# A change to a kernel

A Trainium2 kernel in Tile. Each change is traced through the code before it is run; then its result is given, and at the end why.

## The inputs

From the reference program:

~~~python
kernel_name = 'mk_flamingo_gated_d2_seqx_r2_5f9576'
~~~

The reference program's inputs, by name, type and shape:

~~~text
x: float32 [8, 100, 512]
ctx_1024: float32 [8, 722, 512]
mask_BxS2_ik0: int32 [8, 722]
g_xattn: float32 [2]
g_ffn: float32 [2]
L0_xattn_Wq: float32 [512, 512]
L0_xattn_bq: float32 [512]
L0_xattn_Wk: float32 [512, 512]
L0_xattn_bk: float32 [512]
L0_xattn_Wv: float32 [512, 512]
L0_xattn_bv: float32 [512]
L0_ffn_w1_w: float32 [2048, 512]
L0_ffn_w1_s: float32 [2048]
L0_ffn_w2_w: float32 [2048, 512]
L0_ffn_w2_s: float32 [2048]
L0_ffn_h1_w: float32 [2048, 2048]
L0_ffn_h1_s: float32 [2048]
L0_ffn_h2_w: float32 [2048, 2048]
L0_ffn_h2_s: float32 [2048]
L0_ffn_w3_w: float32 [512, 2048]
L0_ffn_w3_s: float32 [512]
L1_xattn_Wq: float32 [512, 512]
L1_xattn_bq: float32 [512]
L1_xattn_Wk: float32 [512, 512]
L1_xattn_bk: float32 [512]
L1_xattn_Wv: float32 [512, 512]
L1_xattn_bv: float32 [512]
L1_xattn_Wo: float32 [512, 512]
L1_xattn_bo: float32 [512]
L1_ffn_w_gate: float32 [2048, 512]
L1_ffn_w_up: float32 [2048, 512]
L1_ffn_w_down: float32 [512, 2048]
~~~

## The kernel

This version passes the check below. Parts that the changes do not touch are left out, as marked.

~~~python
import math
from contextlib import ExitStack
import concourse.bass as bass
import concourse.tile as tile
from concourse import mybir
from concourse._compat import with_exitstack
from concourse.masks import make_identity
F32 = mybir.dt.float32
F32R = mybir.dt.float32r
BF16 = mybir.dt.bfloat16
FP8 = mybir.dt.float8e4
I32 = mybir.dt.int32
U16 = mybir.dt.uint16
AF = mybir.ActivationFunctionType
ALU = mybir.AluOpType
AX = mybir.AxisListType
PSUM = bass.MemoryType.PSUM
ET = mybir.EngineType
ORDERED = {ET.PE, ET.DVE, ET.Activation, ET.Pool, ET.SP}
B, S, D = 8, 100, 512
SK = 722
H, W = 16, 32
T = B * S
P = 128
KC = D // P
HID = 2048
HC = HID // P
HALF = SK // 2
NK = 6
PARTS = ([(0, 384), (384, 338)], [(0, 362), (362, 360)])
SPLIT_PARTS = [(0, 242), (242, 240), (482, 240)]
KEYS = (
# ... lines 33 to 35 left out
TH, BH = T // 2, B // 2
EPS = 1e-5
MASK_C = 10000.0
MAGIC = 12582912.0
LOWEST = -3.0e38
HIGH = 1.0 - 2.0**-13
LEAP = 4096.0
BY_TANH = range(B - 3)
MM = 1.0 / 600
def flow(tc: tile.TileContext, a: dict, out: bass.AP, verdict):
    nc = tc.nc
    short = verdict is not None
    top = ExitStack()
    top.enter_context(tc.manual_schedule(engines=ORDERED))
    def pool(es, name, bufs=1, side="left", **kw):
        name = name if short else name + "_all"
        return es.enter_context(
            tc.tile_pool(name=name, bufs=bufs, side=side, reuse_waits="tile", **kw)
        )
    const = pool(top, "const")
    small = pool(top, "small", 4)
    rows = pool(top, "rows", 2)
    kv_even = pool(top, "kv_even")
    wts = pool(top, "wts")
    xts = pool(top, "xts")
    ps_sc = pool(top, "ps_sc", 4, space=PSUM)
    ps_p = pool(top, "ps_p", 2, space=PSUM)
    ps_t = pool(top, "ps_t", 2, space=PSUM)
    rooms = {}
    def load(name, shape, tag, home=const, src=None):
        t = home.tile(shape, F32, tag=tag, name=tag)
        nc.sync.dma_start(t, a[name] if src is None else src)
        return t
    def room(shape, name, dtype=F32):
        return wts.tile(shape, dtype, tag="w", name=name, bufs=3)
    def more_room(shape, name, dtype=F32):
        return rooms["more"].tile(shape, dtype, tag="w", name=name)
    def half_room(shape, name, dtype=F32):
        return wts.tile(shape, dtype, tag="half", name=name, bufs=2)
    def weights(src, shape, name):
        t = room(shape, name)
        nc.sync.dma_start(t, src)
        return t
    def in_halves(src, name):
        chunks = []
        for h in range(2):
            t = half_room([P, KC // 2, D], name)
            nc.sync.dma_start(t, src[:, h * KC // 2 : (h + 1) * KC // 2, :])
            chunks += [t[:, c, :] for c in range(KC // 2)]
        return chunks
    def four(tag, dtype=F32):
        return [xts.tile([P, TH], dtype, tag=f"{tag}{c}", name=f"{tag}{c}") for c in range(KC)]
    state = {"fill": iter(()), "owed": 0.0, "pace": 1.0, "spare": iter(())}
    def take(us):
        state["owed"] += us * state["pace"]
        while state["owed"] > 0:
            spent = next(state["fill"], None)
            if spent is None:
                state["owed"] = 0.0
                return
            state["owed"] -= spent
    def refill(made, pace=1.0):
        state["fill"] = made
        state["pace"] = pace
        state["owed"] = 0.0
    mv = const.tile([S, B, 2], F32, tag="mv", name="mv")
    def ln_stats(b):
        st = small.tile([S, 6], F32, tag="st", name="st")
        nc.vector.bn_stats(st, x[:, b, :])
        nc.vector.bn_aggr(mv[:, b, :], st)
    def ln_root(b0, b1, by_scalar=False):
        n = b1 - b0
        v = small.tile([S, n], F32, tag="ln_v", name="ln_v")
        nc.vector.tensor_scalar_add(v, mv[:, b0:b1, 1], EPS)
        r = small.tile([S, n], F32, tag="ln_r", name="ln_r")
        if by_scalar:
            nc.scalar.activation(r, v, AF.Sqrt)
            nc.vector.reciprocal(r, r)
        else:
            nc.gpsimd.tensor_tensor(r, v, root[:, :n], ALU.pow)
        return v, r
    def ln_rstd(v, r):
        n = v.shape[1]
        u = small.tile([S, n], F32, tag="ln_u", name="ln_u")
        nc.vector.tensor_mul(u, r, r)
        nc.vector.tensor_mul(u, u, v)
        nc.vector.tensor_scalar(u, u, -0.5, 1.5, ALU.mult, ALU.add)
        rstd = small.tile([S, n], F32, tag="ln_rstd", name="ln_rstd")
        nc.vector.tensor_mul(rstd, r, u)
        return rstd
    def ln_apply(dst, b, rstd):
        nc.vector.tensor_scalar(dst, x[:, b, :], mv[:, b, 0:1], rstd, ALU.subtract, ALU.mult)
    def ln_turned(h, by_scalar):
        rstd = ln_rstd(*ln_root(h * BH, (h + 1) * BH, by_scalar))
        def normal(i):
            xn = rows.tile([S, D], F32, tag="row", name="xn")
            ln_apply(xn, h * BH + i, rstd[:, i : i + 1])
            return xn
        xn = normal(0)
        yield None, None
        for i in range(BH):
            pt = ps_t.tile([P, KC, S], F32, tag="pst", name="ps_xn")
# ... lines 138 to 143 left out
    def load_ctx(i, part, beside=None):
        k0, kn = PARTS[i // B][part]
        t = rooms["ctx"].tile([P, KC, PARTS[0][0][1]], F32, tag="ctxT", name=f"ctxT{i}_{part}")
        if beside is None:
            nc.sync.dma_start(t[:, :, :kn], a["ctxT"][i % B][:, :, k0 : k0 + kn])
        else:
            for c in range(KC):
                nc.sync.dma_start(beside[0][:, c, :], beside[1][:, c, :])
                nc.sync.dma_start(t[:, c, :kn], a["ctxT"][i % B][:, c, k0 : k0 + kn])
        ctx_tiles[i, part] = t
    def split_ctx(i, part, idle=False):
        k0, kn = SPLIT_PARTS[part]
        sets = [
            rooms["ctx"].tile([P, KC, SPLIT_PARTS[0][1]], F32R, tag=t, name=t, bufs=2)
# ... lines 158 to 160 left out
        for half in range(2):
            cs = slice(half * KC // 2, (half + 1) * KC // 2)
            raw = rooms["ctx"].tile([P, KC // 2, SPLIT_PARTS[0][1]], F32, tag="ctx_raw", name="ctx_raw")
# ... lines 164 to 175 left out
        ctx_tiles[i, part] = sets
    def split_weights(src, rooms3, name, by_vector=True):
        raws = []
        for half in range(2):
            raw = half_room([P, KC // 2, D], name)
            nc.sync.dma_start(raw, src[:, half * KC // 2 : (half + 1) * KC // 2, :])
            raws.append(raw)
        sets = []
        yield sets
        halves = [slice(half * KC // 2, (half + 1) * KC // 2) for half in range(2)]
        sets += [home([P, KC, D], f"{name}_{t}", F32R) for home, t in zip(rooms3, "gm")]
        g, m = sets
        for cs, raw in zip(halves, raws):
# ... lines 189 to 217 left out
    def projections(i, wk, wv, bk, more):
        home = rooms["kv_odd"] if i % 2 else kv_even
        layer = i // B
        kT = home.tile([P, KC, SK], F32, tag="kT", name=f"kT{i}")
        v = [home.tile([P, NK, D // 2], F32, tag=f"v{h}", name=f"v{h}_{i}") for h in range(2)]
        if more and not layer:
            load_ctx(i + 1, 0)
        def make_split():
            for part, (k0, kn) in enumerate(SPLIT_PARTS):
# ... lines 227 to 231 left out
                for oc in range(KC):
                    ps = ps_p.tile([P, 512], F32, tag="ps", name="ps_k")
# ... lines 234 to 243 left out
                for half in range(2):
                    cols = slice(half * 256, (half + 1) * 256)
                    for kc, (r0, rn) in enumerate(KEYS[1]):
                        if not k0 <= r0 < k0 + kn:
                            continue
                        ps = ps_p.tile([P, 512], F32, tag="ps", name="ps_v")
# ... lines 250 to 257 left out
        def make():
            for part, (k0, kn) in enumerate(PARTS[layer]):
# ... lines 260 to 266 left out
                for oc, c in order:
                    if c == 0:
                        sums[oc] = home.tile([P, 512], F32, tag=tag, name="ps_k")
# ... lines 270 to 285 left out
                for kc, (r0, rn) in enumerate(KEYS[layer]):
                    if not k0 <= r0 < k0 + kn:
                        continue
                    ps = ps_p.tile([P, 512], F32, tag="ps", name="ps_v")
# ... lines 290 to 304 left out
    def queries(h, wq, bq, xT, dst, by_scalar=False):
# ... lines 306 to 313 left out
        for oc in range(KC):
            ps = ps_t.tile([P, 512], F32, tag="pst", name="ps_q")
# ... lines 316 to 327 left out
    def turned_room():
        return [
            rooms["pT"].tile([P, TH], F32, tag="pT", name="xT", bufs=6) for _ in range(KC)
        ]
    def attention(layer, kv, follow, qT, bias_of, between, beyond, wo, bv, bo, pick):
        gate = tg[:S, layer : layer + 1]
        def scores(b, oc, h, kT, bias, ps, m2):
            cols = slice(h * HALF, (h + 1) * HALF)
            q0 = b % BH * S
            sc = []
            for j in range(4):
                rs = slice(j * W, (j + 1) * W)
                t = ps_sc.tile([P, 512], F32, tag="sc", name="sc")
                nc.tensor.matmul(
                    t[:S, :HALF],
                    qT[b // BH][oc][rs, q0 : q0 + S],
                    kT[rs, oc, cols],
                    start=True,
                    stop=True,
                )
                sc.append(t)
            for j in range(4):
                nc.vector.tensor_tensor_reduce(
                    ps[j][:, cols],
                    sc[j][:S, :HALF],
                    bias[:, cols],
                    1.0,
                    LOWEST,
                    ALU.add,
                    ALU.max,
                    m2[:, j, h : h + 1],
                )
        def exponents(oc, ps, m2, sums):
            negm = small.tile([S, 4], F32, tag="negm", name="negm")
            nc.vector.reduce_max(negm, m2, axis=AX.X, negate=True)
            yield
            for j in range(4):
# ... lines 365 to 372 left out
        def turn(ps, c, vector):
            k0, kn = KEYS[layer][c]
            bank = ps_t.tile([P, 512], F32, tag="pst", name="ps_pT")
            pt = bank[:, : 4 * S].rearrange("p (j s) -> p j s", j=4)
            for j in range(4):
                nc.tensor.transpose(pt[:kn, j, :], ps[j][:, k0 : k0 + kn], ident[:S, :S])
            sb = rooms["pT"].tile([P, 4, S], F32, tag="pT", name="pT", bufs=6)
            if vector and c % 2:
                nc.vector.tensor_copy(sb[:kn], pt[:kn])
            else:
                nc.scalar.copy(sb[:kn], pt[:kn])
            return sb, bank[:, 4 * S : 5 * S]
        def values(oc, v, pT, o, oT):
            for c, (k0, kn) in enumerate(KEYS[layer]):
                for j in range(4):
                    cols = slice((4 * oc % 8 + j) * W, (4 * oc % 8 + j + 1) * W)
                    nc.tensor.matmul(
                        o[j * W : (j + 1) * W, :],
                        v[oc // 2][:kn, c, cols],
                        pT[c][:kn, j, :],
                        start=(c == 0),
                        stop=(c == NK - 1),
                    )
            nc.vector.tensor_copy(oT[:, oc, :], o)
        def finish(b, oT, sums):
            rinv = small.tile([S, H], F32, tag="rinv", name="rinv")
            nc.vector.reciprocal(rinv, sums)
            yield
            if wo is None:
                pt = ps_t.tile([P, 512], F32, tag="pst", name="ps_ob")
# ... lines 403 to 405 left out
                t = rows.tile([S, D], F32, tag="row", name="t")
# ... lines 407 to 409 left out
                    rinv.unsqueeze(2).to_broadcast([S, H, W]),
                    ALU.mult,
                )
                nc.vector.tensor_add(t, t, bv)
            else:
                pr = ps_t.tile([P, 512], F32, tag="pst", name="ps_rT")
                nc.tensor.transpose(pr[:H, :S], rinv, ident[:S, :S])
                yield
                rT = small.tile([H, S], F32, tag="rT", name="rT")
                nc.vector.tensor_copy(rT, pr[:H, :S])
                yield
                pt = ps_t.tile([P, KC, S], F32, tag="pst", name="ps_r")
                for c in range(KC):
                    nc.tensor.matmul(pt[:, c, :], pick[c // 2][:, c % 2, :, :], rT, start=True, stop=True)
                yield
                nc.vector.tensor_mul(oT, oT, pt)
                yield
                ps = ps_t.tile([P, 512], F32, tag="pst", name="ps_wo")
                for c in range(KC):
                    nc.tensor.matmul(
                        ps[:S, :], oT[:, c, :], wo[c], start=(c == 0), stop=(c == KC - 1)
                    )
                yield
                t = rows.tile([S, D], F32, tag="row", name="t")
                nc.vector.tensor_add(t, ps[:S, :], bo)
            yield
            nc.vector.scalar_tensor_tensor(x[:, b, :], t, gate, x[:, b, :], ALU.mult, ALU.add)
            ln_stats(b)
        held = None
        exps = ending = iter(())
        def settle():
            b0, oc0, v0, ps0, oT0, sums0 = held
            vector = layer == 0 or b0 < B - 1
            dealt = (0, 4) if vector else (0, 2, 4)
            got = []
            for c in range(NK):
                got.append(turn(ps0, c, vector))
                take(0.74)
                if c in dealt:
                    next(exps, None)
                next(state["spare"], None)
            values(oc0, v0, [g[0] for g in got], got[NK - 2][1], oT0)
            if oc0 < KC - 1:
                return iter(())
            end = finish(b0, oT0, sums0)
            next(end)
            return end
        nxt = kv
        for b in range(B):
            for _ in state["fill"]:
                pass
            kT, v = nxt[:2]
            nxt = follow(b)
            refill(nxt[2], 0.88 if layer and b < B - 1 else 1.0)
            bias = bias_of(b)
            sums = small.tile([S, H], F32, tag="sums", name="sums")
            if layer:
                oT = xts.tile([P, KC, S], F32, tag=f"xc{2 + b % 2}", name="oT")
            else:
                oT = rooms["oT"].tile([P, KC, S], F32, tag="oT", name="oT")
            for oc in range(KC):
                ps = [rooms["p"].tile([S, SK], F32, tag="p", name="p") for _ in range(4)]
                m2 = small.tile([S, 4, 2], F32, tag="m2", name="m2")
                scores(b, oc, 0, kT, bias, ps, m2)
                for i in range(5):
                    next(exps, None)
                    take(0.66)
                    if i:
                        next(ending, None)
                for _ in exps:
                    pass
                scores(b, oc, 1, kT, bias, ps, m2)
                exps = exponents(oc, ps, m2, sums)
                for _ in range(3):
                    take(0.73)
                    next(ending, None)
                for _ in ending:
                    pass
                next(exps)
                between(b, oc)
                if held is not None:
                    ending = settle()
                held = (b, oc, v, ps, oT, sums)
                beyond(b, oc)
        def last():
            for _ in exps:
                yield
            take(1.5)
            for _ in settle():
                yield
        return last()
    WT = F32R if short else F32
    COST = TH / 2400 * (1 if short else 4) + 0.016
    def block(src, shape, name):
        w = room(shape, name, WT)
        nc.gpsimd.dma_start(w, src)
        return w
    def split(two, cols, src):
        if short:
            nc.scalar.copy(two[0][:, cols], src)
            nc.vector.tensor_sub(two[1][:, cols], src, two[0][:, cols].bitcast(F32))
        else:
            nc.scalar.copy(two[0][:, cols], src)
    HI_LO = (("xa", "xc"), ("xb", "xa")) if short else (("xa",), ("xb",))
    def normalised(h, tags, by_scalar=False):
        xs = list(zip(*[four(t, WT) for t in tags]))
        for cols, pt in ln_turned(h, by_scalar):
            if pt is not None:
                for c in range(KC):
                    split(xs[c], cols, pt[:, c, :])
            yield xs
    def product(acc, w, ins):
        for c, two in enumerate(ins):
            for k, part in enumerate(two):
                nc.tensor.matmul(
                    acc[:, :TH],
                    w[:, c, :],
                    part,
                    start=(c == 0 and k == 0),
                    stop=(c == len(ins) - 1 and k == len(two) - 1),
                )
                if (c, k) < (len(ins) - 1, len(two) - 1):
                    yield COST
    def feed_forward(hf, xs, sets, work, hooks):
        everything = slice(0, TH)
        def parts(home, oc):
            tags = ("hi", "lo") if short else ("hi",)
            return [
                home(oc).tile([P, TH], WT, tag=f"{t}{oc}", name=f"{t}{oc}") for t in tags
            ]
        h = []
        for op in range(HC // 2):
            w = block(a["w12"][op], [P, 2, 2, KC, P], "w12")
            next(work[0], None)
            for j in range(2):
                oc = 2 * op + j
                acc = []
                for m in range(2):
                    acc.append(ps_sc.tile([P, 512], F32, tag="sc", name="ps_h"))
                    yield from product(acc[m], w[:, m, j, :, :], xs)
                    if m == 0:
                        g = homes[1, 0].tile([P, TH], F32, tag="g", name="g", bufs=2)
                        nc.scalar.activation(
                            g, acc[0][:, :TH], AF.Silu, scale=scales["w1_s"][:, oc : oc + 1]
                        )
                        yield COST
# ... lines 556 to 559 left out
                split(two, everything, g)
                h.append(two)
                yield COST
        for layer, m in enumerate(("h1", "h2")):
            outs = []
            for oc in range(HC):
                w = block(a[m + "_w"][oc], [P, HC, P], m)
                acc = ps_sc.tile([P, 512], F32, tag="sc", name="ps_h")
                yield from product(acc, w, h)
                g = homes[1, 0].tile([P, TH], F32, tag="g", name="g", bufs=2)
                nc.scalar.activation(
# ... lines 571 to 573 left out
                split(two, everything, g)
                outs.append(two)
                next(work[1 + layer], None)
                yield COST
            h = outs
            for _ in work[1 + layer]:
                pass
        hooks[0]()
        yT = four("xc")
        acc = [ps_sc.tile([P, 512], F32, tag="sc", name="ps_w3") for _ in range(KC)]
        for q in range(HC // KC):
            w = block(a["w3_w"][q], [P, KC, D], "w3")
            if q == HC // KC - 1:
                hooks[1]()
            for oc in range(KC):
                cols = slice(oc * P, (oc + 1) * P)
                for c in range(KC):
                    for k, part in enumerate(h[q * KC + c]):
# ... lines 592 to 596 left out
                        yield COST
                if q == HC // KC - 1:
                    nc.scalar.activation(
                        yT[oc], acc[oc][:, :TH], AF.Identity, scale=s3g[:, oc : oc + 1]
                    )
        hooks[2]()
        for i in range(BH):
            pt = ps_t.tile([P, 512], F32, tag="pst", name="ps_y")
# ... lines 605 to 613 left out
    def inspections():
        blocks = [a["w12"][i].rearrange("p a b c d -> p (a b c d)") for i in range(HC // 2)]
        blocks += [a[m][i].rearrange("p a b -> p (a b)") for m in ("h1_w", "h2_w") for i in range(HC)]
        blocks += [a["w3_w"][i].rearrange("p a b -> p (a b)") for i in range(HC // KC)]
        n = HID // 2
        blocks = [src[:, h * n : (h + 1) * n] for src in blocks for h in range(2)]
        home = rooms["seen"]
        seen = home.tile([P, n], I32, tag="seen", name="seen")
        part = home.tile([P, n], I32, tag="part", name="part")
        nc.gpsimd.memset(seen, 0)
        def fetch(src):
            w = home.tile([P, n], F32, tag="w_seen", name="w_seen", bufs=2)
            nc.gpsimd.dma_start(w, src)
            return w
# ... lines 628 to 636 left out
        worst = small.tile([P, 1], F32, tag="worst", name="worst")
        nc.vector.reduce_max(worst, seen, axis=AX.X)
        yield
        pt = ps_t.tile([P, 512], F32, tag="pst", name="ps_seen")
        nc.tensor.transpose(pt[:1, :P], worst, ident)
        most = small.tile([1, 1], F32, tag="most", name="most")
# ... lines 643 to 646 left out
    NAMES = ("w_gate", "w_up", "w_down")
    def mean_weights():
        for name in NAMES:
            sums = small.tile([P, 8], F32, tag="w_sums", name="w_sums")
            for i in range(8):
                w = half_room([P, HID // 2], name)
                cols = slice(i % 2 * HID // 2, (i % 2 + 1) * HID // 2)
                nc.sync.dma_start(w, a[name][i // 2][:, cols])
                yield
                nc.scalar.activation(w, w, AF.Abs, accum_out=sums[:, i : i + 1])
            yield
            row = small.tile([P, 1], F32, tag="w_row", name="w_row")
            nc.vector.reduce_sum(row, sums, axis=AX.X)
            yield
            tot = ps_t.tile([P, 512], F32, tag="pst", name="ps_mean")
            nc.tensor.matmul(tot[:, 0:1], ones, row, start=True, stop=True)
            mean = const.tile([P, 1], F32, tag=name + "_m", name=name + "_m")
            nc.vector.tensor_scalar(mean, tot[:, 0:1], 1.0 / (D * HID), 1e-5, ALU.mult, ALU.max)
            inv = const.tile([P, 1], F32, tag=name + "_i", name=name + "_i")
            nc.vector.reciprocal(inv, mean)
            quant[name] = mean, inv
        mg, mu, md = (quant[name][0] for name in NAMES)
        k = [const.tile([P, 1], F32, tag=f"q_k{i}", name=f"q_k{i}") for i in range(5)]
# ... lines 670 to 675 left out
    dram = top.enter_context(
        tc.tile_pool(name="dram" if short else "dram_all", bufs=1, space=bass.MemoryType.DRAM)
    )
    def quantise_weights():
        pieces = [(name, i) for name in NAMES for i in range(8)]
        for name in NAMES:
            quant[name] += (dram.tile([P, 4, HID], FP8, tag=name, name=name + "_dram"),)
        def fetch(name, i):
            w = half_room([P, HID // 2], name)
            cols = slice(i % 2 * HID // 2, (i % 2 + 1) * HID // 2)
            nc.sync.dma_start(w, a[name][i // 2][:, cols])
            return w, cols
        ahead = fetch(*pieces[0])
        yield
        for k, (name, i) in enumerate(pieces):
# ... lines 691 to 695 left out
            t = rows.tile([P, HID // 2], FP8, tag="row", name="w_small")
            nc.vector.tensor_scalar(t, w, 1.0, None, ALU.min, saturate=False)
            nc.sync.dma_start(quant[name][2][:, i // 2, cols], t)
            yield
    def fetch_quantised():
        for name in NAMES:
            t = more_room([P, 4, HID], name + "_q", FP8)
            nc.sync.dma_start(t, quant[name][2])
            quant[name] = quant[name][:2] + (t,)
    factors = const.tile([S, B, 3], F32, tag="factors", name="factors")
    turned_rows, roots = {}, {}
    def token_roots(b0, b1):
        v, r = ln_root(b0, b1)
        for b in range(b0, b1):
            roots[b] = v[:, b - b0 : b - b0 + 1], r[:, b - b0 : b - b0 + 1]
    def quantised_token_rows(b):
        k = quant["k"]
        rstd = ln_rstd(*roots[b])
        yield
        xn = rows.tile([S, D], F32, tag="row", name="xn4")
        ln_apply(xn, b, rstd)
        yield
        am = small.tile([S, 1], F32, tag="q_am", name="q_am")
        nc.vector.reduce_max(am, xn, axis=AX.X, apply_absolute_value=True)
        nc.vector.tensor_scalar_max(am, am, 1e-5)
        yield
        s = small.tile([S, 1], F32, tag="q_s", name="q_s")
        nc.vector.reciprocal(s, am)
        nc.vector.tensor_scalar_mul(s, s, 127.0)
        nc.vector.tensor_scalar(xn, xn, s, MAGIC, ALU.mult, ALU.add)
        yield
        xq = rows.tile([S, D], BF16, tag="xq", name="xq", bufs=1)
        nc.vector.tensor_scalar(xq, xn, MAGIC, 127.0, ALU.subtract, ALU.min)
        yield
        f = factors[:, b, :]
        if b in BY_TANH:
            nc.vector.tensor_mul(f[:, 0:1], am, k[0][:S])
            nc.vector.tensor_scalar(f[:, 1:2], am, am, k[1][:S], ALU.mult, ALU.mult)
        else:
            nc.vector.tensor_mul(f[:, 0:1], am, k[3][:S])
            nc.vector.tensor_mul(f[:, 1:2], am, k[4][:S])
        nc.vector.tensor_scalar_mul(f[:, 2:3], f[:, 1:2], 127.0)
        turned_rows[b] = xq
    def turn_token_rows(b):
        xq = turned_rows[b]
        pt = ps_t.tile([P, 8, S], BF16, tag="pst", name="ps_xq")
        for c in range(KC):
            nc.tensor.transpose(pt[:, c, :], xq[:, c * P : (c + 1) * P], ident_bf[:S, :S])
        if b % 2 == 0:
            turned_rows["pair"] = xts.tile([P, 2, KC, S], BF16, tag=f"xb{b // 2}", name="xqT")
        turned_rows[b] = turned_rows["pair"][:, b % 2]
        nc.scalar.copy(turned_rows[b], pt[:, :KC, :])
    def hidden_rows(b):
        xqT = turned_rows[b]
        h = room([S, HID], "hid")
        m4 = small.tile([S, 4], F32, tag="q_m4", name="q_m4")
        for oc in range(HID // 512):
            cols = slice(oc * 512, (oc + 1) * 512)
            acc = []
            for name, home, tag in (("w_gate", ps_sc, "sc"), ("w_up", ps_p, "ps")):
                ps = home.tile([P, 512], F32, tag=tag, name="ps_gu")
                acc.append(ps)
                for c in range(KC):
                    nc.tensor.matmul(
                        ps[:S, :],
                        xqT[:, c, :],
                        quant[name][2][:, c, cols],
                        start=(c == 0),
                        stop=(c == KC - 1),
                    )
                    if c < KC - 1:
                        yield STEP
                if len(acc) == 1:
                    g = rows.tile([S, 512], F32, tag="row", name="g4")
                    func = AF.Tanh if b in BY_TANH else AF.Silu
                    nc.scalar.activation(g, ps[:S, :], func, scale=factors[:, b, 0:1])
                    yield STEP
            if b in BY_TANH:
                nc.vector.scalar_tensor_tensor(g, g, 1.0, acc[0][:S, :], ALU.add, ALU.mult)
            nc.vector.tensor_mul(h[:, cols], g, acc[1][:S, :])
            nc.vector.reduce_max(
                m4[:, oc : oc + 1], h[:, cols], axis=AX.X, apply_absolute_value=True
            )
            yield STEP
        return h, m4
    STEP = D / 2400 + 0.002
    def quantised_hidden(b, h, m4):
        am = small.tile([S, 1], F32, tag="q_am", name="q_am")
        nc.vector.reduce_max(am, m4, axis=AX.X)
        nc.vector.tensor_scalar(am, am, factors[:, b, 1:2], 1e-5, ALU.mult, ALU.max)
        s = small.tile([S, 1], F32, tag="q_s", name="q_s")
        nc.vector.reciprocal(s, am)
        nc.vector.tensor_mul(s, s, factors[:, b, 2:3])
        fd = small.tile([S, 1], F32, tag="fd", name="fd")
        nc.vector.tensor_mul(fd, am, quant["k"][2][:S])
        hq = rooms["q2"].tile([S, HID], BF16, tag="hq", name="hq", bufs=2)
        engine = nc.gpsimd if b < B - 2 else nc.vector
        engine.tensor_scalar(h, h, s, MAGIC, ALU.mult, ALU.add)
        engine.tensor_scalar(hq, h, -MAGIC, 1.0, ALU.add, ALU.mult)
        return hq, fd
    def down_rows(b, hq, fd):
        hqT = rooms["q2"].tile([P, HC, S], BF16, tag="hqT", name="hqT", bufs=2)
        for q in range(2):
            pt = ps_t.tile([P, 8, S], BF16, tag="pst", name="ps_hq")
            for c in range(8):
                k = q * 8 + c
                nc.tensor.transpose(pt[:, c, :], hq[:, k * P : (k + 1) * P], ident_bf[:S, :S])
            nc.scalar.copy(hqT[:, q * 8 : (q + 1) * 8, :], pt)
            yield 0.5
        ps = ps_p.tile([P, 512], F32, tag="ps", name="ps_down")
        for c in range(HC):
            nc.tensor.matmul(
                ps[:S, :],
                hqT[:, c, :],
                quant["w_down"][2][:, c // KC, (c % KC) * D : (c % KC + 1) * D],
                start=(c == 0),
                stop=(c == HC - 1),
            )
            if c < HC - 1:
                yield STEP
        y = rows.tile([S, D], F32, tag="row", name="y4")
        nc.vector.scalar_tensor_tensor(y, ps[:S, :], fd, x[:, b, :], ALU.mult, ALU.add)
        nc.sync.dma_start(out[b], y)
        yield STEP
    def ffn_quantised():
        held = None
        for b in range(B - 1):
            h, m4 = yield from hidden_rows(b)
            now = quantised_hidden(b, h, m4)
            if held is not None:
                yield from down_rows(b - 1, *held)
            held = now
        yield from down_rows(B - 2, *held)
    left, right = ExitStack(), ExitStack()
    if short:
        rooms["seen"] = pool(left, "seen")
    masks = pool(left, "masks", 2)
    rooms["ctx"] = pool(left, "ctx0", 3)
    rooms["kv_odd"] = pool(right, "kv_odd0", side="right")
    rooms["p"] = pool(right, "p0", 8, side="right")
    rooms["pT"] = pool(right, "pT0", side="right")
    rooms["oT"] = pool(right, "oT0", 2, side="right")
    bk = load("L0_bk", [P, KC], "bk0")
    wk = room([P, KC, D], "wk0")
    load_ctx(0, 0, (wk, a["L0_Wk"]))
    wv = weights(a["L0_Wv"], [P, KC, D], "wv0")
    x = const.tile([S, B, D], F32, tag="x", name="x")
# ... lines 843 to 846 left out
    bq = load("L0_bq", [P, KC], "bq0")
    bv = load(None, [S, D], "brow", const, a["L0_bv"].partition_broadcast(S))
    gates = const.tile([P, 4], F32, tag="gates", name="gates")
    nc.sync.dma_start(gates[:, 0:2], a["g_xattn"].partition_broadcast(P))
    nc.sync.dma_start(gates[:, 2:4], a["g_ffn"].partition_broadcast(P))
    ident = const.tile([P, P], F32, tag="ident", name="ident")
    make_identity(nc, ident)
    ident_bf = const.tile([P, P], BF16, tag="ident_bf", name="ident_bf")
    nc.vector.tensor_copy(ident_bf, ident)
    ones = const.tile([P, P], F32, tag="ones", name="ones")
    nc.vector.memset(ones, 1.0)
    zero = const.tile([S, 1], F32, tag="zero", name="zero")
    nc.vector.memset(zero, 0.0)
    root = const.tile([S, BH], F32, tag="root", name="root")
    nc.vector.memset(root, -0.5)
    tg = const.tile([P, 4], F32, tag="tg", name="tg")
    def mask_bias(b):
        mf = masks.tile([S, SK], F32, tag="mask", name="mask")
# ... lines 865 to 872 left out
        mm = small.tile([S, 1], F32, tag="mask_m", name="mask_m")
# ... lines 874 to 877 left out
    biases = {}
    kv = projections(0, wk, wv, bk, True)
    refill(kv[2])
    qT = [four("xa"), four("xb")]
    for b in range(BH):
        ln_stats(b)
    made = queries(0, wq, bq, turned_room(), qT[0])
    next(made)
    take(19.5)
    for i, _ in enumerate(made):
        take(1.1)
        if i >= BH:
            ln_stats(i)
    made = queries(1, wq, bq, turned_room(), qT[1])
    next(made)
    take(2.2)
    for _ in made:
        take(1.1)
    nc.scalar.activation(tg, gates, AF.Tanh)
    for _ in mask_bias(0):
        pass
    wk1 = weights(a["L1_Wk"], [P, KC, D], "wk1")
    bk1 = load("L1_bk", [P, KC], "bk1")
    later = {}
    def follow0(b):
        if b + 1 < B:
            return projections(b + 1, wk, wv, bk, True)
        later["kv"] = projections(B, wk1, later["wv"], bk1, False)
        return later["kv"]
    entering = iter(())
    def between0(b, oc):
        nonlocal entering
        for _ in range(4 if 4 * (b * KC + oc) < 2 * (HC // 2 + 2 * HC + HC // KC) else 0):
            next(inspected, None)
        if (b, oc) in ((B - 1, KC - 3), (B - 1, KC - 2)):
            next(inspected, None)
        if oc == 1 and b + 1 < B:
            state["spare"] = mask_bias(b + 1)
            next(state["spare"])
        if oc == 2:
            for _ in state["spare"]:
                pass
        if (b, oc) == (B - 2, KC - 1):
            later["wv"] = weights(a["L1_Wv"], [P, KC, D], "wv1")
            entering = normalised(0, HI_LO[0])
    def beyond0(b, oc):
        if (b, oc) >= (B - 2, KC - 1):
            later["xs"] = next(entering)
    ending = attention(0, kv, follow0, qT, lambda b: biases[b], between0, beyond0, None, bv, None, None)
    for _ in inspected:
        pass
    for _ in state["fill"]:
        pass
    left.close()
    scales = {k: load(k, [P, HC], k) for k in ("w1_s", "w2_s", "h1_s", "h2_s")}
    s3g = load(None, [P, KC], "s3", const, a["w3_s"].rearrange("o (c p) -> p (o c)", p=P))
    nc.vector.tensor_scalar_mul(s3g, s3g, tg[:, 2:3])
    homes = {(1, 0): pool(left, "hidden1a")}
    def home_1(oc):
        return homes[1, 2 * oc // HC]
    def home_2(oc):
        return homes[2, 0]
    def nothing(*_):
        pass
    def second_tokens():
        for later["xs"] in normalised(1, HI_LO[1], True):
            yield
    means, quantising = mean_weights(), quantise_weights()
    def beside_first():
        for _ in range(HC // 4):
            for n in range(2):
                for _ in range(1 + n):
                    next(means)
                yield
    def beside_hidden():
        for i in range(HC):
            for _ in range(2 if i % 4 == 3 else 1):
                next(means, None)
            yield
    def beside_second():
        tokens = second_tokens()
        for i in range(HC):
            if i % 3 == 0:
                next(tokens, None)
            next(quantising)
            yield
        for _ in tokens:
            pass
# ... lines 966 to 974 left out
    for _ in ending:
# ... lines 976 to 979 left out
    for _ in state["fill"]:
        pass
    second = {}
    def second_queries():
        wq = in_halves(a["L1_Wq"], "wq1")
        bq = load("L1_bq", [P, KC], "bq1")
        second["bq"] = bq
        second["qT"] = [four("xb")]
        made = queries(0, wq, bq, four("xc"), second["qT"][0], True)
        next(made)
        yield
        yield
        yield from made
    def keys_ahead():
        second["wk"] = split_weights(a["L1_Wk"], [more_room] * 3, "wk1")
        next(second["wk"])
        yield
    def make_room():
        left.close()
        rooms["more"] = pool(left, "more", 3)
        rooms["ctx"] = pool(ctx1, "ctx1")
        for sets in second["wk"]:
            second["wk"] = sets
        split_ctx(B + 1, 0, True)
        second["wv"] = split_weights(a["L1_Wv"], [room] * 3, "wv1", False)
        next(second["wv"])
    def make_values():
        next(second["wv"])
    def make_more_room():
        right.close()
        rooms["kv_odd"] = pool(right, "kv_odd1", side="right")
        rooms["p"] = pool(right, "p1", 8, side="right")
        rooms["pT"] = pool(right, "pT1", side="right")
    def end_values():
        for sets in second["wv"]:
            second["wv"] = sets
    def after(*parts):
        for part in parts:
            yield from part
    ctx1 = ExitStack()
    refill(
        feed_forward(
            1,
            later["xs"],
            (home_2, home_1, home_2),
            (quantising, after(quantising, second_queries()), keys_ahead()),
            [make_room, make_values, make_more_room, end_values],
        )
    )
    for _ in state["fill"]:
        pass
    second["wq"] = in_halves(a["L1_Wq"], "wq1")
    wo = []
    bo = load(None, [S, D], "brow", const, a["L1_bo"].partition_broadcast(S))
    pick = []
    def output_bias():
        for g in range(2):
            t = xts.tile([H, 2, 4, W], F32, tag=f"xc{g}", name="pick")
# ... lines 1038 to 1043 left out
            )
            pick.append(t)
        bv = rows.tile([S, D], F32, tag="row", name="bv1")
        nc.sync.dma_start(bv, a["L1_bv"].partition_broadcast(S))
        wo.extend(in_halves(a["L1_Wo"], "wo1"))
        yield
        pt = ps_t.tile([P, KC, S], F32, tag="pst", name="ps_bvT")
        for c in range(KC):
            nc.tensor.transpose(pt[:, c, :], bv[:, c * P : (c + 1) * P], ident[:S, :S])
        bvr = rooms["pT"].tile([P, KC, S], F32, tag="pT", name="bvr", bufs=6)
        nc.vector.tensor_copy(bvr, pt)
        take(0.7)
        ps = ps_t.tile([P, 512], F32, tag="pst", name="ps_bv")
        for c in range(KC):
            nc.tensor.matmul(
                ps[:S, :], bvr[:, c, :], wo[c], start=(c == 0), stop=(c == KC - 1)
            )
        nc.vector.tensor_add(bo, ps[:S, :], bo)
        yield
    def follow1(b):
        if b + 1 < B:
            return projections(B + b + 1, second["wk"], second["wv"], bk1, b + 2 < B)
        ctx1.close()
        rooms["q2"] = pool(left, "q2")
        return None, None, ffn_quantised()
    outputs = output_bias()
    def between1(b, oc):
        if (b, oc) == (0, 0):
            second["qT"].append(four("xa"))
            for _ in queries(1, second["wq"], second["bq"], turned_room(), second["qT"][1], True):
                take(0.7)
        if b == 0 and oc < 2:
            next(outputs)
        if (b, oc) == (B - 2, KC - 1):
            fetch_quantised()
        if (b, oc) in rooting:
            token_roots(*rooting[b, oc])
        for _ in state["spare"]:
            pass
        if (b, oc) in turning:
            turn_token_rows(turning[b, oc] - 1)
        if (b, oc) in rounding:
            state["spare"] = quantised_token_rows(rounding[b, oc])
    rooting = {(3, 3): (0, 3), (4, 1): (3, 4), (5, 1): (4, 5), (6, 1): (5, 6), (7, 1): (6, 7)}
    rounding = {(4, 0): 0, (4, 2): 1, (5, 0): 2, (5, 2): 3, (6, 0): 4, (6, 2): 5, (7, 2): 6}
    turning = {(4, 2): 1, (5, 0): 2, (5, 2): 3, (6, 0): 4, (6, 2): 5, (7, 0): 6, (7, 3): 7}
    ending = attention(
        1,
        later["kv"],
        follow1,
        second["qT"],
        lambda b: zero.to_broadcast([S, SK]),
        between1,
        nothing,
        wo,
        None,
        bo,
        pick,
    )
    for _ in ending:
        take(1.1)
    token_roots(B - 1, B)
    for _ in quantised_token_rows(B - 1):
        take(0.8)
    turn_token_rows(B - 1)
    take(1.2)
    made = hidden_rows(B - 1)
    while True:
        try:
            next(made)
            take(0.1)
        except StopIteration as end:
            h, m4 = end.value
            break
    hq, fd = quantised_hidden(B - 1, h, m4)
    for _ in state["fill"]:
        pass
    for _ in down_rows(B - 1, hq, fd):
        pass
    for es in (left, right, top):
        es.close()
@with_exitstack
def flamingo_gated(ctx: ExitStack, tc: tile.TileContext, a: dict, out: bass.AP):
    nc = tc.nc
    keep = ctx.enter_context(tc.tile_pool(name="verdict", bufs=1))
    verdict = keep.tile([1, 1], I32, tag="verdict", name="verdict")
    flow(tc, a, out, verdict)
    general = nc.values_load(verdict[0:1, 0:1], min_val=0, max_val=1)
    with tc.If(general == 1):
        flow(tc, a, out, None)
def _layout(i):
    import numpy as np
    def square(w):
        return w.T.reshape(KC, P, D).transpose(1, 0, 2)
    def column(v):
        return v.reshape(-1, P).T
    def row(v):
        return v.reshape(1, -1)
    def paired(w):
        return w.reshape(HC // 2, 2, P, KC, P).transpose(0, 4, 1, 3, 2)
    def hidden(w):
        return w.reshape(HC, P, HC, P).transpose(0, 3, 2, 1)
    def back(w):
        return w.T.reshape(HC // KC, KC, P, D).transpose(0, 2, 1, 3)
    r = {
        "x": i["x"].transpose(1, 0, 2),
        "ctxT": i["ctx_1024"].transpose(0, 2, 1).reshape(B, KC, P, SK).transpose(0, 2, 1, 3),
        "mask": i["mask_BxS2_ik0"],
        "g_xattn": row(i["g_xattn"]),
        "g_ffn": row(i["g_ffn"]),
        "w12": np.stack([paired(i["L0_ffn_w1_w"]), paired(i["L0_ffn_w2_w"])], axis=2),
        "h1_w": hidden(i["L0_ffn_h1_w"]),
        "h2_w": hidden(i["L0_ffn_h2_w"]),
        "w3_w": back(i["L0_ffn_w3_w"]),
        "w3_s": row(i["L0_ffn_w3_s"]),
        "L1_Wo": square(i["L1_xattn_Wo"]),
        "L1_bo": row(i["L1_xattn_bo"]),
        "w_gate": i["L1_ffn_w_gate"].T.reshape(KC, P, HID),
        "w_up": i["L1_ffn_w_up"].T.reshape(KC, P, HID),
        "w_down": back(i["L1_ffn_w_down"]).reshape(HC // KC, P, HID),
    }
    for k in ("w1_s", "w2_s", "h1_s", "h2_s"):
        r[k] = column(i["L0_ffn_" + k])
    for layer in ("L0", "L1"):
# ... lines 1168 to 1170 left out
        r[f"{layer}_bk"] = column(i[f"{layer}_xattn_bk"])
        r[f"{layer}_bv"] = row(i[f"{layer}_xattn_bv"])
    return {k: np.ascontiguousarray(v) for k, v in r.items()}
def kernel(**inputs):
    import concourse.bacc as _bacc
    import numpy as np
    from concourse.bass_utils import run_bass_kernel_spmd as _run
    laid = _layout({k: np.asarray(v) for k, v in inputs.items()})
    nc = _bacc.Bacc("TRN2", target_bir_lowering=False, num_devices=1)
    arrays, args = {}, {}
    for name, v in laid.items():
        arrays[f"in_{name}"] = v
        args[name] = nc.dram_tensor(
            f"in_{name}", v.shape, mybir.dt.from_np(v.dtype), kind="ExternalInput"
        ).ap()
    out = nc.dram_tensor("out_0", (B, S, D), F32, kind="ExternalOutput").ap()
    with tile.TileContext(nc) as tc:
        flamingo_gated(tc, args, out)
    r = _run(nc, [arrays], core_ids=[0])
    return r.results[0]["out_0"]
~~~

## The check

Each version is built for the chip and then run in the instruction-level simulator with its race detector on. The run must end, and the outputs must be finite and agree with the reference within bounds. A version can fail by a data race, a semaphore race, a deadlock, NaN or inf, wrong values, a read of memory that it has not written, or a refusal by the build. The simulator fills memory that was never written with NaN and refuses most reads of bytes that still belong to an earlier tile. Tile gives a tile its slot at its first write; tiles of one tag take their slots in the order in which the code first writes them, while other ready work may be reordered; a deadlock over slots is found when the kernel is built.

## Change 1, to the kernel above

~~~diff
--- before.py
+++ after.py
@@ -86,10 +86,22 @@
     def four(tag, dtype=F32):
         return [xts.tile([P, TH], dtype, tag=f"{tag}{c}", name=f"{tag}{c}") for c in range(KC)]
     state = {"fill": iter(()), "owed": 0.0, "pace": 1.0, "spare": iter(())}
-    def take(us):
+    products = []
+    def next_product():
+        while products:
+            spent = next(products[0], None)
+            if spent is not None:
+                return spent
+            products.pop(0)
+        return None
+    def take(us, product=False):
         state["owed"] += us * state["pace"]
         while state["owed"] > 0:
-            spent = next(state["fill"], None)
+            spent = next_product() if product else None
+            if spent is None:
+                spent = next(state["fill"], None)
+            if spent is None:
+                spent = next_product()
             if spent is None:
                 state["owed"] = 0.0
                 return
@@ -416,7 +428,7 @@
                 nc.tensor.transpose(pr[:H, :S], rinv, ident[:S, :S])
                 yield
                 rT = small.tile([H, S], F32, tag="rT", name="rT")
-                nc.vector.tensor_copy(rT, pr[:H, :S])
+                nc.scalar.copy(rT, pr[:H, :S])
                 yield
                 pt = ps_t.tile([P, KC, S], F32, tag="pst", name="ps_r")
                 for c in range(KC):
@@ -429,10 +441,12 @@
                     nc.tensor.matmul(
                         ps[:S, :], oT[:, c, :], wo[c], start=(c == 0), stop=(c == KC - 1)
                     )
-                yield
+                if b < B - 1:
+                    yield
                 t = rows.tile([S, D], F32, tag="row", name="t")
                 nc.vector.tensor_add(t, ps[:S, :], bo)
-            yield
+            if wo is None or b < B - 1:
+                yield
             nc.vector.scalar_tensor_tensor(x[:, b, :], t, gate, x[:, b, :], ALU.mult, ALU.add)
             ln_stats(b)
         held = None
@@ -473,7 +487,7 @@
                 scores(b, oc, 0, kT, bias, ps, m2)
                 for i in range(5):
                     next(exps, None)
-                    take(0.66)
+                    take(0.66, True)
                     if i:
                         next(ending, None)
                 for _ in exps:
@@ -747,12 +761,15 @@
         nc.scalar.copy(turned_rows[b], pt[:, :KC, :])
     def hidden_rows(b):
         xqT = turned_rows[b]
+        if b == BY_TANH.stop:
+            t = small.tile([S, 1], F32, tag="silu", name="silu")
+            nc.scalar.activation(t, zero, AF.Silu)
         h = room([S, HID], "hid")
         m4 = small.tile([S, 4], F32, tag="q_m4", name="q_m4")
         for oc in range(HID // 512):
             cols = slice(oc * 512, (oc + 1) * 512)
             acc = []
-            for name, home, tag in (("w_gate", ps_sc, "sc"), ("w_up", ps_p, "ps")):
+            for name, home, tag in (("w_gate", ps_sc, "sc"), ("w_up", ps_sc, "sc")):
                 ps = home.tile([P, 512], F32, tag=tag, name="ps_gu")
                 acc.append(ps)
                 for c in range(KC):
@@ -766,7 +783,7 @@
                     if c < KC - 1:
                         yield STEP
                 if len(acc) == 1:
-                    g = rows.tile([S, 512], F32, tag="row", name="g4")
+                    g = rooms["q2"].tile([S, 512], F32, tag="g4", name="g4", bufs=2)
                     func = AF.Tanh if b in BY_TANH else AF.Silu
                     nc.scalar.activation(g, ps[:S, :], func, scale=factors[:, b, 0:1])
                     yield STEP
@@ -788,20 +805,26 @@
         nc.vector.tensor_mul(s, s, factors[:, b, 2:3])
         fd = small.tile([S, 1], F32, tag="fd", name="fd")
         nc.vector.tensor_mul(fd, am, quant["k"][2][:S])
-        hq = rooms["q2"].tile([S, HID], BF16, tag="hq", name="hq", bufs=2)
+        if b < B - 1:
+            hq = rooms["q2"].tile([S, HID], BF16, tag="hq", name="hq", bufs=2)
+        else:
+            hq = kv_even.tile([S, HID], BF16, tag="v0", name="hq_last")
         engine = nc.gpsimd if b < B - 2 else nc.vector
         engine.tensor_scalar(h, h, s, MAGIC, ALU.mult, ALU.add)
         engine.tensor_scalar(hq, h, -MAGIC, 1.0, ALU.add, ALU.mult)
         return hq, fd
-    def down_rows(b, hq, fd):
-        hqT = rooms["q2"].tile([P, HC, S], BF16, tag="hqT", name="hqT", bufs=2)
+    def turn_hidden(b, hq):
+        hqT = rooms["q2"].tile([P, HC, S], BF16, tag="hqT", name="hqT", bufs=4)
         for q in range(2):
             pt = ps_t.tile([P, 8, S], BF16, tag="pst", name="ps_hq")
             for c in range(8):
                 k = q * 8 + c
                 nc.tensor.transpose(pt[:, c, :], hq[:, k * P : (k + 1) * P], ident_bf[:S, :S])
             nc.scalar.copy(hqT[:, q * 8 : (q + 1) * 8, :], pt)
+            turned_rows[b, "hidden"] = hqT
             yield 0.5
+    def down_rows(b, fd):
+        hqT = turned_rows[b, "hidden"]
         ps = ps_p.tile([P, 512], F32, tag="ps", name="ps_down")
         for c in range(HC):
             nc.tensor.matmul(
@@ -820,12 +843,18 @@
     def ffn_quantised():
         held = None
         for b in range(B - 1):
-            h, m4 = yield from hidden_rows(b)
-            now = quantised_hidden(b, h, m4)
-            if held is not None:
-                yield from down_rows(b - 1, *held)
-            held = now
-        yield from down_rows(B - 2, *held)
+            made = hidden_rows(b)
+            for k in range(4 * 8):
+                yield next(made)
+                if k == 23 and held is not None:
+                    yield from turn_hidden(b - 1, held[0])
+                    products.append(down_rows(b - 1, held[1]))
+            try:
+                next(made)
+            except StopIteration as end:
+                h, m4 = end.value
+            held = quantised_hidden(b, h, m4)
+        later["rows"] = held
     left, right = ExitStack(), ExitStack()
     if short:
         rooms["seen"] = pool(left, "seen")
@@ -1104,7 +1133,7 @@
         take(1.1)
     token_roots(B - 1, B)
     for _ in quantised_token_rows(B - 1):
-        take(0.8)
+        take(1.0, True)
     turn_token_rows(B - 1)
     take(1.2)
     made = hidden_rows(B - 1)
@@ -1118,7 +1147,19 @@
     hq, fd = quantised_hidden(B - 1, h, m4)
     for _ in state["fill"]:
         pass
-    for _ in down_rows(B - 1, hq, fd):
+    while next_product() is not None:
+        pass
+    hq6, fd6 = later["rows"]
+    for _ in turn_hidden(B - 2, hq6):
+        pass
+    made = down_rows(B - 2, fd6)
+    for _ in range(HC // 2):
+        next(made)
+    for _ in turn_hidden(B - 1, hq):
+        pass
+    for _ in made:
+        pass
+    for _ in down_rows(B - 1, fd):
         pass
     for es in (left, right, top):
         es.close()
~~~

### Trace

1. Hunks in order.
 - `products`, `next_product` and `take(us, product)`: Python-side issue order only.
 - `finish`: `rT` is copied by ScalarE; two yields go for `b == B - 1` in layer 1.
 - Score loop: `take(0.66, True)`.
 - `hidden_rows`: a dummy Silu into `small` tag `silu`. Both accumulators move to `ps_sc` tag `sc` (4 banks). `g4` moves to `q2`, 2 slots.
 - `quantised_hidden`: the last `hq` goes to `kv_even` tag `v0`.
 - `turn_hidden` is split from `down_rows`; `hqT` has 4 slots.
 - `ffn_quantised`: turns after k = 23, then queues `down_rows`; row 6 goes to `later["rows"]`.
 - Tail: `take(1.0, True)`, drain of the fill, drain of the products, then rows 6 and 7 by hand.

2. Operands. `nc.scalar.copy(rT, pr[:H, :S])` reads PSUM and writes SBUF, which the Trainium skill's PSUM page allows ScalarE. The dummy Silu reads `zero`, memset before layer 0, and nothing reads its result. `hq_last` takes 2048 * 2 = 4096 bytes; `v0` holds 6 * 256 * 4 = 6144. The last `kv_even` values tile is i = 14, used by attention row 6, whose `values` are issued long before. It fits and is free.

3. Could `sc` run out? `hidden_rows` holds at most two banks, gate and up. `scores` then needs four tiles from two free banks, but score tile 0 is freed by its DVE reduce, which does not depend on matmul 3, so PE waits and then proceeds. In the tail two generators, rows 6 and 7, hold at most two each, which makes 4 of 4. A generator's next pair follows its own earlier reads in program order. Closed.

4. Space in `q2`: before, 2 * 4096 + 2 * 3200 = 14592 bytes. After, 2 * 4096 + 4 * 3200 + 2 * 2048 = 25088. The freed `ctx1` pool depends on left-out lines of `split_ctx`, and the left/right total cannot be formed, so this stays open. `g4` has one live tile per generator, two generators, two slots: fine.

5. What now lives longer? `down_rows(b, fd)` is delayed, and it is the last reader of both `hqT` and `fd`:
 `nc.vector.scalar_tensor_tensor(y, ps[:S, :], fd, ...)`.
 `fd = small.tile([S, 1], F32, tag="fd", name="fd")` comes from `small = pool(top, "small", 4)`: four slots. Question: how many `fd` tiles are written before their readers are issued?

6. Costs. `STEP` = 512/2400 + 0.002 = 0.2153. `hidden_rows` has 4 * 8 = 32 yields = 6.89. `turn_hidden` is 1.0. `down_rows` has 15 + 1 yields = 3.45. On the fill clock row 0 ends at 6.89, and each later row adds 7.89. Product n-1 is queued at about 6.89 + 7.89(n-1) + 6.17: rows 0 to 5 at 13.1, 20.9, 28.8, 36.7, 44.6, 52.5. The fill ends at 54.2.

7. Budgets during attention row 7, pace 1.0. Each `oc` gives 5 * 0.66 = 3.3 to products first, then 3 * 0.73 + 6 * 0.74 = 6.63 to the fill.
 - oc 0: no product yet, fill 9.9.
 - oc 1: fill to about 13.2, so at most a step or so of product 0, then fill to 19.9.
 - oc 2: products 3.3, fill 26.5.
 - oc 3: products 3.3, fill 33.1.
 Products so far: about 6.5, where rows 0 and 1 together need 6.89.

8. After the loop. `last()` takes 1.1 for each remaining `exponents` yield (E of them; that loop is partly left out), then 1.5, then 4.44 in `settle`. `finish` at b = 7 has four yields left after `next(end)`: transpose, copy, `ps_r` matmuls, multiply, which is 4.4. All of this goes to the fill: 33.1 + 10.3 + 1.1E = 43.4 + 1.1E. Then `quantised_token_rows` has five yields, `take(1.0, True)` each: 5.0 to products. Product total is about 11.4, or 53 steps. Rows 0, 1 and 2 need 48 steps; row 3 needs 64. So three `down_rows` complete and row 3 does not.

9. Next `take(1.2)` and 32 times `take(0.1)` add 4.4 to the fill, reaching about 47.8 + 1.1E, normally below 54.2, so no fallback to products occurs. Then `hq, fd = quantised_hidden(B - 1, h, m4)` writes fd of row 7. Then `for _ in state["fill"]: pass` runs the rest of `ffn_quantised`, which writes fd of row 6. This loop never calls `next_product`. Only after it comes `while next_product() is not None`.

10. Live `fd` tiles at that point: rows 3, 4, 5 (readers still queued), row 7 (reader at the very end), and now row 6. That is five tiles on four slots. The first write of fd 6, `nc.vector.tensor_mul(fd, am, quant["k"][2][:S])`, needs a slot whose release is the VectorE `scalar_tensor_tensor` of `down_rows(3)`. That instruction is issued later on the same engine, and `ORDERED` contains `ET.DVE`, so it cannot be moved ahead. The write waits for its own successor.

11. Does the unseen E rescue it? If E is small, step 10 holds. If E is about 3 or more, the fill passes 46.3, where fd 5 is written, before the 5.0 of product time. Row 1 then lacks about two steps (6.5 against 6.89), so rows 1 to 5 may already be five live tiles. A larger E could let the fill finish before fd 7, but that case has already crossed the fd 5 point, and completing row 3 would need eleven more product steps. Neither way clears the count with confidence; most values of E fail.

12. Remaining places. `hqT`: rows 1 to 4 at most before the 5.0 of products, later 3, 4, 5, so four slots suffice. `hq`: row b is turned at k = 23 of row b + 1, so two slots suffice. The `ps` banks hold one `down_rows` accumulator at a time. `turned_rows[b, "hidden"]` is set before its product is queued. Values are unaltered in arithmetic.

13. Weighing: the space sum of `q2` is open but unproven. The `fd` count is a cycle over slots on one ordered engine: writing row 6's tile waits for a read queued behind it. The forecast is a deadlock found when the kernel is built.

Verdict before the run: it deadlocks (chance of passing: 10 in 100).

### Result

The version deadlocked.

~~~text
DeadlockException: Deadlock detected!
Tile fd_16903 (needed by I-16904, InstTensorTensor from kernel.py::807) is waiting for a slot of tag 'fd' (without tag= or offset=, a tile's tag is its name) of pool 'small' (bufs=4); all of that tag's slots are held by fd_16358, fd_16529, fd_16753, fd_16839.
Tile ps_down_16942 (needed by I-16943, InstMatmult from kernel.py::830) is waiting for a slot of tag 'ps' of pool 'ps_p' (bufs=2); all of that tag's slots are held by ps_down_16711, ps_down_16922.
If the tiles on a line above must be live at the same time, raise bufs= for their tag or give some of them another tag.
  line 1228, in kernel: with tile.TileContext(nc) as tc:
~~~

## Trying a fix

Step 10 found it: fd_16903 is row 6's tile, and the four holders are rows 3, 4, 5 and 7. The ps line follows: ps_down_16711's VectorE reader stands behind I-16904. Each row's scale needs its own place until down_rows; factors has one per row.

~~~diff
--- before.py
+++ after.py
@@ -804,5 +804,5 @@
         nc.vector.reciprocal(s, am)
         nc.vector.tensor_mul(s, s, factors[:, b, 2:3])
-        fd = small.tile([S, 1], F32, tag="fd", name="fd")
+        fd = factors[:, b, 0:1]
         nc.vector.tensor_mul(fd, am, quant["k"][2][:S])
         if b < B - 1:
~~~

Column 0 of a row in factors is last read by that row's gate activations, all issued before quantised_hidden, so it can hold fd until down_rows. No slot is rotated and no space is added. The ps wait should vanish with the fd wait. The hqT count stays at four or fewer, and the sc count at four. The remaining risk is the space of q2, or another slot cycle that this deadlock hid. Chance of passing: 85 in 100.

The patched version passed the check.

The run confirms that taking `fd` out of the rotating slots ends the deadlock, and that the enlarged `q2` fits; the patched version was not run on a chip. The patch cures the fault. It overwrites only the scale of the gate activations in column 0, which nothing reads after them, and keeps the deferred `down_rows`. Matching the four holders to rows 3, 4, 5 and 7 is likely, as it rests on the partly left-out `exponents`.

## Why change 1 failed

The deciding rule is that a slot is released by its tile's last access, here its last reader, and on an engine kept in code order a reader that the code issues after the write waiting for the slot cannot move ahead of that write. It comes from the code's `ORDERED` list and the build's message.

The earlier kernel ran `yield from down_rows(b - 1, *held)` directly after `quantised_hidden`, so at most three `fd` tiles were live.

On a chip. The build stops while the instructions are being ordered, so no program exists and nothing reaches a chip.

The trace in hindsight. The forecast was right. Step 10 decided it.

Step 1 is false in "Both accumulators move": `w_gate` already used `ps_sc`, and only `w_up` moved. Step 12 is false in "hold one `down_rows` accumulator at a time": the message shows two held and a third waiting, though as a consequence.

E, in steps 8 and 11, rested on the partly left-out `exponents`, and "most values of E fail" was a guess. The ids fit the small-E branch, since `ps_down_16711` precedes `fd_16753`, likely row 5. The space doubt of step 4 is settled by the patched version, which keeps the enlarged `q2`.

To carry over. When a change defers a consumer into a queue, list every tile it still reads, small scalars included, and count how many are first written before the queue drains. Compare that count with the tag's `bufs`, especially where the freeing read is issued later on the same ordered engine.
